# A change to a kernel

A Trainium2 kernel in raw Bass. Each change is traced through the code before it is run; then its result is given, and at the end why.

## The inputs

From the reference program:

~~~python
kernel_name = 'mk_lm_tower_d2_tok_ids512_r4_0eac89'
~~~

The reference program's inputs, by name, type and shape:

~~~text
x: int32 [8, 1024]
L0_tok_bin_embeddings: float32 [51, 128]
L0_tok_w1: float32 [1, 128]
L0_tok_b1: float32 [128]
L0_tok_w2: float32 [128, 128]
L0_tok_b2: float32 [128]
L0_attn_ln1_g: float32 [128]
L0_attn_ln1_b: float32 [128]
L0_attn_ln2_g: float32 [128]
L0_attn_ln2_b: float32 [128]
L0_attn_time_decay: float32 [128]
L0_attn_tm_q: float32 [1, 1, 128]
L0_attn_tm_k: float32 [1, 1, 128]
L0_attn_tm_v: float32 [1, 1, 128]
L0_attn_tm_g: float32 [1, 1, 128]
L0_attn_Wq: float32 [128, 128]
L0_attn_Wk: float32 [128, 128]
L0_attn_Wv: float32 [128, 128]
L0_attn_Wg: float32 [128, 128]
L0_attn_Wo: float32 [128, 128]
L0_attn_rms_scale: float32 [128]
L0_attn_W1: float32 [512, 128]
L0_attn_W2: float32 [128, 512]
L0_ffn_Wr: float32 [128, 8]
L0_ffn_W1: float32 [8, 128, 512]
L0_ffn_b1: float32 [8, 512]
L0_ffn_W2: float32 [8, 512, 128]
L0_ffn_b2: float32 [8, 128]
L1_attn_Lambda_re: float32 [128, 64]
L1_attn_Lambda_im: float32 [128, 64]
L1_attn_P: float32 [128, 64, 2]
L1_attn_B: float32 [128, 64, 2]
L1_attn_C: float32 [128, 64, 2]
L1_attn_D: float32 [128]
L1_attn_log_step: float32 [128]
L1_ffn_gate_w: float32 [4, 128]
L1_ffn_thr_w: float32 [1, 128]
L1_ffn_fc1_w: float32 [4, 128, 128]
L1_ffn_lora_A: float32 [4, 128, 16]
L1_ffn_lora_B: float32 [4, 16, 128]
L1_ffn_fc2_w: float32 [4, 128, 128]
~~~

## The kernel

This version passes the check below. Parts that the changes do not touch are left out, as marked.

~~~python
import numpy as np
import concourse.bass as bass
from concourse import mybir
from contextlib import ExitStack
F32 = mybir.dt.float32
I32 = mybir.dt.int32
U32 = mybir.dt.uint32
ALU = mybir.AluOpType
ACT = mybir.ActivationFunctionType
AX = mybir.AxisListType
P = 128
BATCH, SEQ, D = 8, 1024, 128
TILES = SEQ // P
NT = BATCH * TILES
# ... lines 15 to 27 left out
class Mem:
# ... lines 29 to 31 left out
    def sb(self, name, shape, dt=F32):
        return self.ctx.enter_context(self.nc.sbuf_tensor(f"{self.tag}_{name}", shape, dt))
    def ps(self, shape=(P, HALF)):
        bank = self.banks[:, self.used, 0:int(np.prod(shape[1:]))]
# ... lines 36 to 67 left out
def refine_root(nc, st, r, var, tmp):
    TT = nc.vector.tensor_tensor
    st.link(TT(tmp[:, :], r[:, :], r[:, :], ALU.mult))
    st.link(TT(tmp[:, :], tmp[:, :], var[:, :], ALU.mult))
    st.link(nc.vector.tensor_scalar(tmp[:, :], tmp[:, :], -0.5, 1.5, ALU.mult, ALU.add))
    st.link(TT(r[:, :], r[:, :], tmp[:, :], ALU.mult))
def merge_stats(nc, st, stats, mean, sq, var):
    nc.vector.tensor_tensor(mean, stats[:, :, 1], stats[:, :, 4], ALU.add)
    nc.vector.tensor_tensor(sq, stats[:, :, 1], stats[:, :, 4], ALU.subtract)
# ... lines 77 to 79 left out
    st.link(nc.vector.tensor_tensor(sq, sq, sq, ALU.mult))
    return nc.vector.scalar_tensor_tensor(out=var, in0=sq, scalar=0.25, in1=var, op0=ALU.mult, op1=ALU.add)
def row_stats(nc, k, stats, mean, rstd, tag):
    with ExitStack() as ctx:
        m = Mem(nc, ctx, tag, k["banks"])
        var, sq = m.sb("var", [P, NT]), m.sb("sq", [P, NT])
        s_dve, s_var, s_guess, s_act = m.sem("dve"), m.sem("var"), m.sem("guess"), m.sem("act")
        with nc.Block() as block:
            @block.vector
            def _(dve):
                st = Steps(dve, s_dve)
                merge_stats(nc, st, stats[:, :, :], mean[:, :], sq[:, :], var[:, :]).then_inc(s_var, 1)
                dve.wait_ge(s_guess, 1)
                refine_root(nc, st, rstd, var, sq)
# ... lines 94 to 98 left out
def load_constants(nc, w, k):
    with ExitStack() as ctx:
# ... lines 101 to 119 left out
        with nc.Block() as block:
# ... lines 121 to 138 left out
            def _(pool):
                nc.gpsimd.memset(k["ones"][:, :], 1.0).then_inc(s_id, 1)
# ... lines 141 to 145 left out
                nc.gpsimd.affine_select(out=k["ident"][:, :], in_=k["ones"][:, :], compare_op=ALU.is_equal,
# ... lines 147 to 161 left out
def embed_tokens(nc, w, k, H, stats):
    with ExitStack() as ctx:
# ... lines 164 to 192 left out
        with nc.Block() as block:
# ... lines 194 to 204 left out
            def _(pe):
# ... lines 206 to 212 left out
                def similarity(g, u):
                    pe.wait_ge(s_relu, g + 1)
                    after(pe, s_sub, g - 1)
                    for s in range(4):
                        ins = nc.tensor.matmul(psim[u][:, s, :], hT[u][:, P * s:P * s + P], simw[:, :], start=True, stop=True, skip_group_check=True)
# ... lines 218 to 225 left out
                def embed(g, u):
                    pe.wait_ge(s_pTc, g + 1)
                    after(pe, s_out, g - 1)
                    for s in range(2):
                        ins = nc.tensor.matmul(pe_[u][:, 2 * P * s:2 * P * s + 2 * P], pT[u][:, P * s:P * s + P], k["bins"][:, :],
                                               start=True, stop=True, skip_group_check=True)
# ... lines 232 to 273 left out
            def _(dve):
# ... lines 275 to 296 left out
                def weigh(g, u):
# ... lines 298 to 300 left out
                    st.link(nc.vector.reciprocal(inv[u][:, :], sm[u][:, :]))
# ... lines 302 to 319 left out
def constants(nc, m):
    k = {n: m.sb(n, [P, P]) for n in ("ident", "ones", "row0", "Wq", "Wk", "Wv", "Wg", "Wo")}
    k["banks"] = m.ctx.enter_context(nc.psum_tensor("banks", [P, 8, HALF], F32))
# ... lines 323 to 326 left out
    k["bins"] = m.sb("bins", [P, 2 * P])
    k["neg_half"] = m.sb("neg_half", [P, 16])
    k["cols"] = m.sb("cols", [P, 16])
    for j, n in enumerate(("b1", "ln1_g", "ln1_b", "ln2_g", "ln2_b", "time_decay", "rms", "tm_q", "tm_k", "tm_v", "tm_g")):
        k[n] = k["cols"][:, j:j + 1]
    return k
LEVELS = (64, 32, 16, 8, 4)
NL = len(LEVELS)
NEAR = LEVELS[-1]
UNIT = 2 * P
STEP = ((0, 2), (2, 5))
HEADS, DH = 4, 32
def attention_tables():
    see = np.zeros((P, NL, P), np.float32)
    for l, b in enumerate(LEVELS):
# ... lines 342 to 348 stand in the diff
    with ExitStack() as ctx:
        m = Mem(nc, ctx, "dst", k["banks"])
        var, sq, var2 = (m.sb(n, [P, NT]) for n in ("var", "sq", "var2"))
        s_dve, s_var, s_out = m.sem("dve"), m.sem("var"), m.sem("guess")
        s_act = m.sem("act")
        TT, TS = nc.vector.tensor_tensor, nc.vector.tensor_scalar
        with nc.Block() as block:
            @block.vector
            def _(dve):
                st = Steps(dve, s_dve)
                TT(mean[:, :], stats[:, :, 1], stats[:, :, 4], ALU.add)
                TT(sq[:, :], stats[:, :, 1], stats[:, :, 4], ALU.subtract)
                st.link(TT(var[:, :], stats[:, :, 2], stats[:, :, 5], ALU.add))
                TS(mean[:, :], mean[:, :], 0.5, None, ALU.mult)
                TS(var[:, :], var[:, :], 1.0 / D, None, ALU.mult)
                st.link(TT(sq[:, :], sq[:, :], sq[:, :], ALU.mult))
                st.link(nc.vector.scalar_tensor_tensor(out=var[:, :], in0=sq[:, :], scalar=0.25, in1=var[:, :], op0=ALU.mult, op1=ALU.add))
                TS(var2[:, :], var[:, :], 1e-5, None, ALU.add).then_inc(s_var, 1)
                dve.wait_ge(s_out, 1)
                refine_root(nc, st, rstd, var2, sq)
                st.link(TT(sq[:, :], rstd[:, :], rstd[:, :], ALU.mult))
                st.link(TT(sq[:, :], sq[:, :], var[:, :], ALU.mult))
                TS(var2[:, :], sq[:, :], 1e-5, None, ALU.add).then_inc(s_var, 1)
                dve.wait_ge(s_out, 2)
                refine_root(nc, st, rstd2, var2, sq)
# ... lines 374 to 378 left out
                    guess_root(nc, act, dst, var2, s_out, s_act, j)
def attention(nc, w, k, H, X2, mean, rstd, stats):
    with ExitStack() as ctx:
        m = Mem(nc, ctx, "at", k["banks"])
        rstd2 = m.sb("rstd2", [P, NT])
        double_stats(nc, k, stats, mean, rstd, rstd2)
        shift, shift2 = m.sb("shift", [P, NT]), m.sb("shift2", [P, NT])
        flat = lambda t: t[:, :, :].rearrange("p a b -> p (a b)")
        xn = m.sb("xn", [P, TILES, P])
        hs = m.sb("hs", [P, SEQ + 1])
        dk = m.sb("dk", [P, SEQ])
        xm = [m.sb(f"xm{j}", [P, SEQ]) for j in range(4)]
        q, kk = m.sb("q", [P, SEQ]), m.sb("k", [P, SEQ])
        sq = xm[0:2]
        z, qz = m.sb("z", [P, SEQ]), m.sb("qz", [P, SEQ])
# ... lines 394 to 400 stand in the diff
        vT, rg, dv = m.sb("vT", [P, SEQ]), m.sb("rg", [P, SEQ]), m.sb("dv", [P, SEQ])
# ... lines 402 to 408 stand in the diff
        state = m.sb("state", [P, TILES, P])
        kendT = m.sb("kendT", [P, TILES - 1, P])
        ssv, root = m.sb("ssv", [P, 16]), m.sb("root", [P, 16])
        rz = m.sb("rz", [P, TILES * HEADS])
        half = m.sb("half", [P, 16])
        PS = k["banks"]
        two_banks = lambda b, n=2 * HALF: PS[:, b:b + 2, :].rearrange("p a b -> p (a b)")[:, 0:n]
        S = {n: m.sem(n) for n in (
            "in lam ready shift xn res turned hs diff mix proj projc xvc ss ssv root rms rb qn exp "
            "v vT g vc01 vc23 vc4 kt u Zs rzb nearp nearc vsb vTsb gsb vcsb ktsb qk kend kc qc qin near1 near23 um state rz rg "
            "scoreA scoreB maskA maskB maskC av att wo x2 dveM dveO dveC dveF").split()}
        left = lambda t, h: t.rearrange("p (n s c) -> p n s c", s=2, c=h)[:, :, 0, :]
        right = lambda t, h: t.rearrange("p (n s c) -> p n s c", s=2, c=h)[:, :, 1, :]
        tiles = lambda t: t.rearrange("p (n t) -> p n t", t=P)
        blocks = lambda t: t.rearrange("p (n c) -> p n c", c=NEAR)
# ... lines 424 to 426 left out
        with nc.Block() as block:
            @block.sync
            def _(sp):
                for dst, src in ((see, "c_see"), (heads, "c_heads"), (pick, "c_pick"), (up, "c_up"), (down, "c_down")):
# ... lines 431 to 433 left out
            def _(pool):
                TT = nc.gpsimd.tensor_tensor
                def mix(b, first):
                    pool.wait_ge(S["hs"], 2 * b + 2)
                    if not first:
                        pool.wait_ge(S["kt"], b)
                    TT(dk[:, :], hs[:, 1:SEQ + 1], hs[:, 0:SEQ], ALU.subtract).then_inc(S["diff"], 1)
                    pool.wait_ge(S["ssv"], b + 1)
                    TT(root[:, :], ssv[:, :], half[:, :], ALU.pow).then_inc(S["root"], 1)
                def operands(b, first):
                    pool.wait_ge(S["exp"], 2 * b + 2)
                    TT(tiles(dk[:, :]), tiles(kk[:, :]), rpw[:, 1:P + 1].unsqueeze(1).broadcast_to([P, TILES, P]),
# ... lines 446 to 453 left out
                    TT(tiles(qin[:, :]), tiles(q[:, :]), pw[:, 1:P + 1].unsqueeze(1).broadcast_to([P, TILES, P]), ALU.mult).then_inc(S["qin"], 1)
# ... lines 455 to 464 left out
            def _(act):
                def new_tokens(b, first):
                    if not first:
                        act.wait_ge(S["turned"], 2 * b)
                    for t in range(TILES):
                        n = b * TILES + t
                        ins = nc.scalar.activation(xn[:, t, :], H[:, n, :], ACT.Identity, bias=shift2[:, bass.ds(n, 1)], scale=rstd2[:, bass.ds(n, 1)])
                    ins.then_inc(S["xn"], 1)
                def residual(b):
                    for t in range(TILES):
                        n = b * TILES + t
                        ins = nc.scalar.activation(X2[:, n, :], H[:, n, :], ACT.Identity, bias=shift[:, bass.ds(n, 1)], scale=rstd[:, bass.ds(n, 1)])
                    ins.then_inc(S["res"], 1)
                def keep_turned(b):
                    for j in range(2):
                        act.wait_ge(S["turned"], 2 * b + j + 1)
                        nc.scalar.activation(hs[:, 1 + HALF * j:1 + HALF * j + HALF], PS[:, 4 + j, :], ACT.Identity,
                                             bias=k["ln1_b"], scale=k["ln1_g"]).then_inc(S["hs"], 1)
                def keep_proj(b, a, first):
# ... lines 484 to 486 left out
                    for j in range(2):
                        c = slice(HALF * j, HALF * j + HALF)
                        act.wait_ge(S["proj"], 4 * b + 2 * (1 - a) + j + 1)
                        nc.scalar.copy((q, kk)[a][:, c], PS[:, PROJ[a][j], :])
                        nc.scalar.activation(sq[a][:, c], PS[:, PROJ[a][j], :], ACT.Square).then_inc(S["projc"], 1)
# ... lines 492 to 496 left out
                def exponential(b, j):
                    a = (q, kk)[j]
                    act.wait_ge(S["qn"], 4 * b + 2 * j + 2)
                    nc.scalar.activation(a[:, :], a[:, :], ACT.Exp, scale=k["rms"]).then_inc(S["exp"], 1)
                def operands(b, first, last):
# ... lines 502 to 510 left out
                    nc.scalar.activation(rg[:, :], two_banks(0), ACT.Tanh, scale=0.5).then_inc(S["gsb"], 1)
# ... lines 512 to 515 left out
                    nc.scalar.copy(flat(kendT), two_banks(2, P * (TILES - 1))).then_inc(S["ktsb"], 1)
# ... lines 517 to 520 left out
                def own_blocks(b, k_):
# ... lines 522 to 524 left out
                    for l in range(*STEP[0]):
                        h = LEVELS[l]
                        for s in range(P // h):
                            r, c = slice(h * s, h * s + h), slice(P * l + h * s, P * l + h * s + h)
                            ins = nc.scalar.copy(pm[0][r, :, c], PS[r, 0:HEADS, c])
# ... lines 530 to 565 left out
            def _(pe):
                mm = nc.tensor.matmul
                def turn(b, first):
                    pe.wait_ge(S["xn"], b + 1)
                    if not first:
                        pe.wait_ge(S["x2"], 2 * (b - 1))
                    for j in range(2):
                        for t in range(4):
                            ins = nc.tensor.transpose(PS[:, 4 + j, P * t:P * t + P], xn[:, 4 * j + t, :], k["ident"][:, :])
                        ins.then_inc(S["turned"], 1)
                def project(b):
                    for a in (1, 0):
                        pe.wait_ge(S["mix"], 4 * b + 2 - a)
                        for j in range(2):
                            if a == 0:
                                pe.wait_ge(S["hs"], 2 * b + j + 1)
                            mm(PS[:, PROJ[a][j], :], k[("Wq", "Wk")[a]][:, :], xm[a][:, HALF * j:HALF * j + HALF],
                               start=True, stop=True).then_inc(S["proj"], 1)
                def squares(b):
                    pe.wait_ge(S["projc"], 4 * b + 4)
# ... lines 586 to 597 stand in the diff
                        for t in range(4):
                            n = 4 * j + t
                            ins = nc.tensor.transpose(PS[:, RB[j], P * t:P * t + P], ssv[:, n:n + 1].broadcast_to([P, P]), k["ident"][:, :])
                        ins.then_inc(S["rb"], 1)
                def gather_out(b):
                    pe.wait_ge(S["att"], b + 1)
                    for t in range(TILES):
                        ins = mm(PS[:, 4 + t // 4, P * (t % 4):P * (t % 4) + P], dv[:, P * t:P * t + P], k["Wo"][:, :],
                                 start=True, stop=True, skip_group_check=True)
                    ins.then_inc(S["wo"], 1)
                def operands(b, first, last):
                    if not first:
                        pe.wait_ge(S["maskB"], KS // 2 * b)
                    for t in range(TILES):
                        ins = mm(PS[:, 2 + t // 4, P * (t % 4):P * (t % 4) + P], xm[2][:, P * t:P * t + P], k["Wv"][:, :],
                                 start=True, stop=True, skip_group_check=True)
                    ins.then_inc(S["v"], 1)
# ... lines 615 to 622 stand in the diff
                            ins = mm(PS[:, b0 + j, :], k[Wn][:, :], xm[x_][:, HALF * j:HALF * j + HALF], start=True, stop=True)
                        ins.then_inc(S[name], 1)
                    pe.wait_ge(S["xvc"], b + 1)
                    for name, b0, lo, hi, free in (("vc01", 2, 0, 2, "vsb"), ("vc23", 6, 2, 4, "vTsb"), ("vc4", 0, 4, 5, "gsb")):
                        pe.wait_ge(S[free], b + 1)
                        for l in range(lo, hi):
                            for g in range(UNITS):
                                ins = mm(PS[:, b0 + l - lo, P * g:P * g + P], xvc[:, l, P * g:P * g + P], k["Wv"][:, :],
                                         start=True, stop=True, skip_group_check=True)
                        ins.then_inc(S[name], 1)
                    pe.wait_ge(S["vcsb"], 3 * b + 1)
                    pe.wait_ge(S["kend"], b + 1)
                    for n in range(TILES - 1):
                        ins = nc.tensor.transpose(PS[:, 2 + n // 4, P * (n % 4):P * (n % 4) + P], dk[:, P * n:P * n + P], k["ident"][:, :])
                    ins.then_inc(S["kt"], 1)
                    if not last:
                        turn(b + 1, False)
                    pe.wait_ge(S["vcsb"], 3 * b + 2)
                    pe.wait_ge(S["qk"], b + 1)
                    for j in range(2):
                        ins = mm(PS[:, 6 + j, :], heads[:, :], near[0][:, HALF * j:HALF * j + HALF], start=True, stop=True)
                    ins.then_inc(S["nearp"], 1)
                    pe.wait_ge(S["vcsb"], 3 * b + 3)
                    pe.wait_ge(S["near1"], b + 1)
                    mm(PS[:, 0, :], heads[:, :], near[1][:, 0:HALF], start=True, stop=True)
                    mm(PS[:, 1, 0:n_near(1) - HALF], heads[:, :], near[1][:, HALF:n_near(1)], start=True, stop=True).then_inc(S["nearp"], 1)
                    pe.wait_ge(S["ktsb"], b + 1)
# ... lines 650 to 671 stand in the diff
                            ins = mm(PS[DH * h:DH * h + DH, 6 + t // 4, P * (t % 4):P * (t % 4) + P], rz[:, n:n + 1].broadcast_to([P, DH]),
                                     k["ident"][:, :], start=True, stop=True, skip_group_check=True)
                    ins.then_inc(S["rzb"], 1)
                def scores(k_, hs_, name):
                    g, (lo, hi) = k_ // 2, STEP[k_ % 2]
                    for l in range(lo, hi):
                        for h in hs_:
                            r = slice(DH * h, DH * h + DH)
                            ins = mm(PS[:, h, P * (l - lo):P * (l - lo) + P], kc[r, l, P * g:P * g + P], qc[r, l, P * g:P * g + P],
                                     start=True, stop=True, skip_group_check=True)
                    ins.then_inc(S[name], 1)
                def values(k_):
                    g, (lo, hi) = k_ // 2, STEP[k_ % 2]
                    dst = PS[:, 4 + g // 2, UNIT * (g % 2):UNIT * (g % 2) + UNIT]
                    for l in range(lo, hi):
                        later = right(dst, LEVELS[l])
                        for h in range(HEADS):
                            r = slice(DH * h, DH * h + DH)
                            ins = mm(later[r], vc[:, l, g, r], pm[k_ % 2][:, h, P * (l - lo):P * (l - lo) + P],
                                     start=False, stop=False, skip_group_check=True)
                    ins.then_inc(S["av"], 1)
                def core(b, first, last):
                    pe.wait_ge(S["kc"], b + 1)
                    pe.wait_ge(S["qc"], b + 1)
                    for k_ in range(KS):
# ... lines 697 to 700 left out
                                pe.wait_ge(S["mask" + name], KS // 2 * b + k_ // 2)
                            elif k_ == 0 and name == "B":
                                pe.wait_ge(S["um"], b + 1)
                            elif k_ == 0 and not last:
                                pe.wait_ge(S["projc"], 4 * b + 6)
                            scores(k_, hs_, "score" + name)
                        if k_ % 4 == 0:
                            if k_ == 0:
                                pe.wait_ge(S["qin"], b + 1)
                                pe.wait_ge(S["state"], b + 1)
                                if not last:
                                    pe.wait_ge(S["projc"], 4 * b + 8)
                                else:
                                    pe.wait_ge(S["x2"], 2 * b)
                            for n in range(k_, k_ + 4):
                                mm(PS[:, 4 + n // 4, P * (n % 4):P * (n % 4) + P], state[:, n, :], qin[:, P * n:P * n + P],
# ... lines 717 to 744 stand in the diff
                    operands(b, False, False)
                    core(b, False, False)
                operands(BATCH - 1, False, True)
                core(BATCH - 1, False, True)
                gather_out(BATCH - 1)
            @block.vector
            def _(dve):
                TT, TS, STT = nc.vector.tensor_tensor, nc.vector.tensor_scalar, nc.vector.scalar_tensor_tensor
                def mixed(b, j):
                    STT(out=xm[j][:, :], in0=dk[:, :], scalar=(k["tm_q"], k["tm_k"], k["tm_v"], k["tm_g"])[j], in1=hs[:, 0:SEQ],
                        op0=ALU.mult, op1=ALU.add).then_inc(S["mix"], 1)
                def mean_square(b):
                    dve.wait_ge(S["ss"], b + 1)
                    TS(ssv[:, :], PS[:, 6, 0:16], 1.0 / D, None, ALU.mult).then_inc(S["ssv"], 1)
                def root_mean(st, b):
                    dve.wait_ge(S["root"], b + 1)
                    st.link(TS(root[:, :], root[:, :], 1e-8, None, ALU.add))
                    nc.vector.reciprocal(ssv[:, :], root[:, :]).then_inc(S["rms"], 1)
                def scaled(b, a):
                    for j in (2 * a, 2 * a + 1):
                        t, c = (q, kk)[a], slice(HALF * (j % 2), HALF * (j % 2) + HALF)
                        dve.wait_ge(S["rb"], 4 * b + j + 1)
                        TT(t[:, c], t[:, c], PS[:, RB[j], :], ALU.mult).then_inc(S["qn"], 1)
                def finish(b):
                    st = Steps(dve, S["dveF"], b, 1)
                    dve.wait_ge(S["av"], KS * b + KS)
                    dve.wait_ge(S["rg"], b + 1)
                    st.link(TT(dv[:, :], dv[:, :], two_banks(4), ALU.add))
                    TT(dv[:, :], dv[:, :], rg[:, :], ALU.mult).then_inc(S["att"], 1)
                    st.close()
                def add_out(b):
                    dve.wait_ge(S["wo"], b + 1)
                    dve.wait_ge(S["res"], b + 1)
                    for j in range(2):
                        n = bass.ds(b * TILES + 4 * j, 4)
                        TT(X2[:, n, :], X2[:, n, :], PS[:, 4 + j, :].rearrange("p (a b) -> p a b", a=4), ALU.add).then_inc(S["x2"], 1)
                def out_stats(b):
                    dve.wait_ge(S["x2"], 2 * b + 2)
                    for t in range(TILES):
                        nc.vector.bn_stats(stats[:, b * TILES + t, :], X2[:, b * TILES + t, :])
# ... lines 785 to 790 left out
                def operands(b, first, last):
# ... lines 792 to 795 left out
                        finish(b - 1)
                    pair(1).then_inc(S["near1"], 1)
                    st.link(TT(qz[:, :], q[:, :], z[:, :], ALU.mult))
                    if not first:
                        add_out(b - 1)
                    pair(2)
                    pair(3).then_inc(S["near23"], 1)
                    for l, h in enumerate(LEVELS):
                        ins = TT(qc[:, l, :].rearrange("p (n c) -> p n c", c=h), right(q[:, :], h),
                                 pw[:, 0:h].unsqueeze(1).broadcast_to([P, SEQ // (2 * h), h]), ALU.mult)
                    ins.then_inc(S["qc"], 1)
                    dve.wait_ge(S["nearp"], 3 * b + 1)
                    dve.wait_ge(S["vTsb"], b + 1)
                    TT(dv[:, :], vT[:, :], two_banks(6), ALU.mult).then_inc(S["nearc"], 1)
                    dve.wait_ge(S["nearp"], 3 * b + 2)
# ... lines 811 to 816 stand in the diff
                    dve.wait_ge(S["um"], b + 1)
                    for n in range(1, TILES - 1):
                        ins = STT(out=state[:, n + 1, :], in0=state[:, n, :], scalar=pw[:, P:P + 1], in1=state[:, n + 1, :], op0=ALU.mult, op1=ALU.add)
                        if n < TILES - 2:
# ... lines 821 to 830 stand in the diff
                    TT(cut(2, tmp2), cut(2, PS[:, 6, :]), earlier(2), ALU.mult)
                    TT(cut(3, tmp3), cut(3, PS[:, 7, 0:n_near(3)]), earlier(3), ALU.mult).then_inc(S["nearc"], 1)
                    dve.wait_ge(S["nearc"], 3 * b + 3)
                    st.link(TT(later(2, dv[:, :]), later(2, dv[:, :]), cut(2, tmp2), ALU.add))
                    st.link(TT(later(3, dv[:, :]), later(3, dv[:, :]), cut(3, tmp3), ALU.add))
                def gate(b):
                    dve.wait_ge(S["rzb"], b + 1)
                    dve.wait_ge(S["gsb"], b + 1)
                    STT(out=rg[:, :], in0=rg[:, :], scalar=1.0, in1=two_banks(6), op0=ALU.add, op1=ALU.mult).then_inc(S["rg"], 1)
                def core(b, first, last):
                    stm = Steps(dve, S["dveM"], b + 1, 1)
                    stc = Steps(dve, S["dveC"], b, 2)
                    for k_ in range(KS):
                        lo, hi = STEP[1]
                        for name, h0, h1 in (("A", 0, 2), ("B", 2, HEADS)) if k_ % 2 else ():
                            dve.wait_ge(S["score" + name], KS * b + k_ + 1)
                            if k_ >= 2:
# ... lines 848 to 871 stand in the diff
                STT(out=shift[:, :], in0=mean[:, :], scalar=-1.0, in1=rstd[:, :], op0=ALU.mult, op1=ALU.mult)
                STT(out=shift2[:, :], in0=mean[:, :], scalar=-1.0, in1=rstd2[:, :], op0=ALU.mult, op1=ALU.mult).then_inc(S["shift"], 1)
                TS(lnl[:, 0:1], k["time_decay"], 80.0, None, ALU.min).then_inc(S["lam"], 1)
                dve.wait_ge(S["lam"], 2)
                TS(lnl[:, 0:1], lnl[:, 1:2], -1.0, -1e4, ALU.mult, ALU.max).then_inc(S["lam"], 1)
                dve.wait_ge(S["lam"], 4)
                dve.wait_ge(S["in"], 80)
                st0 = Steps(dve, S["dveM"], 0, 1)
                dve.wait_ge(S["diff"], 1)
                for j in (1, 0, 2, 3):
                    mixed(0, j)
                mean_square(0)
                root_mean(st0, 0)
                scaled(0, 0)
                scaled(0, 1)
# ... lines 887 to 901 left out
def mlp(nc, w, k, H, X2, mean, rstd, stats, acc, load_next, next_loads):
    with ExitStack() as ctx:
# ... lines 904 to 917 left out
        with nc.Block() as block:
# ... lines 919 to 966 left out
            def _(pe):
# ... lines 968 to 978 left out
                def down(g, u):
                    pe.wait_ge(s_gelu, 4 * g + 4)
                    after(pe, s_out, g - 1)
                    for t in range(4):
                        for f in range(4):
                            ins = nc.tensor.matmul(po[u][:, t, :], hid[u][:, f, P * t:P * t + P], k["W2T"][:, f, :],
                                                   start=(f == 0), stop=(f == 3), skip_group_check=True)
# ... lines 986 to 994 left out
def moe_tables():
    n = np.arange(P)
    same = (n[:, None] % EXPERTS == n[None, :] % EXPERTS).astype(np.float32)
    ahead = same * (n[:, None] // EXPERTS < n[None, :] // EXPERTS)
    nt = np.zeros((P, 2 * NT), np.float32)
    nt[:, 0:NT] = np.arange(NT)
    nt[:, NT:] = np.arange(P)[:, None]
    io = np.zeros((P, P), np.float32) + np.arange(P, dtype=np.float32)
    return {"c_same": same, "c_ahead": ahead.astype(np.float32), "c_ids": nt, "c_iota": io}
# ... lines 1004 to 1096 left out
def moe_select(nc, w, k, rows, rt, ssm, HX, LM):
    with ExitStack() as ctx:
# ... lines 1099 to 1121 left out
        s_S, s_Sc, s_act2, s_dve5 = two("S"), two("Sc"), m.sem("act2"), m.sem("dve5")
# ... lines 1123 to 1126 left out
        with nc.Block() as block:
# ... lines 1128 to 1135 left out
            def _(pe):
# ... lines 1137 to 1139 left out
                nc.tensor.matmul(pa[:, P:P + 4], mxr[:, :, :].rearrange("p a b -> p (a b)"), k["ones"][0:1, 0:4],
# ... lines 1141 to 1148 left out
                def sums(i, u):
                    pe.wait_ge(s_R[u], i + 1)
                    pe.wait_ge(s_Sc[u % 2], 2 * i + u // 2)
                    for q in range(LQ):
                        ins = nc.tensor.matmul(ps[u % 2][:, q, :], R[u][:, P * q:P * q + P], W2[:, i * 4 + u, :, :].rearrange("p a b -> p (a b)"),
                                               start=True, stop=True, skip_group_check=True)
# ... lines 1155 to 1204 left out
            def _(dve):
# ... lines 1206 to 1216 left out
                def share():
                    dve.wait_ge(s_pe, 3)
                    st.link(nc.vector.reciprocal(inv[:, :], pa[:, 0:1]))
# ... lines 1220 to 1252 left out
                s6.link(nc.vector.tensor_tensor_scan(scan[:, :], k["ones"][:, 0:1].broadcast_to([P, HALF]), eq[:, :], 0.0, ALU.mult, ALU.add))
# ... lines 1254 to 1257 left out
                s6.link(nc.vector.tensor_tensor_scan(scan[:, :], k["ones"][:, 0:1].broadcast_to([P, HALF]), mask[:, :], 0.0, ALU.mult, ALU.add))
# ... lines 1259 to 1277 left out
def moe_experts(nc, w, k, rows, acc, rt, y, s_scatter, ssm, HX, LM, fwds, done, outer):
# ... lines 1279 to 1283 left out
    with ExitStack() as ctx:
# ... lines 1285 to 1307 left out
        with nc.Block() as block:
# ... lines 1309 to 1416 left out
            def _(pe):
# ... lines 1418 to 1443 left out
                def down(e):
                    u = e % 2
                    for h in range(2):
                        pe.wait_ge(s_gelu, 8 * e + 4 * h + 4)
                        after(pe, s_out, 2 * e + h - 1)
                        for t in range(4):
                            for f in range(4):
                                nc.tensor.matmul(po[h][:, t, :], hid[h][:, f, P * t:P * t + P], W2[u][:, f, :],
                                                 start=(f == 0), stop=False, skip_group_check=True)
                            ins = nc.tensor.matmul(po[h][:, t, :], k["row0"][:, :], b2[u][:, :], start=False, stop=True, skip_group_check=True)
# ... lines 1454 to 1476 left out
def ffn(nc, w, k, H, mean, rstd, out, raw, Ar):
    with ExitStack() as ctx:
# ... lines 1479 to 1498 left out
        (s_xn, s_turned, s_xT, s_fc1, s_hid, s_low, s_lowc, s_gate, s_gatec, s_exp, s_weight, s_wide, s_wT, s_wl, s_o, s_y, s_dve2) = (m.sem(n) for n in (
            "xn", "turned", "xT", "fc1", "hid", "low", "lowc", "gate", "gatec", "exp", "weight", "wide", "wT", "wl", "o", "y", "dve2"))
# ... lines 1501 to 1503 left out
        with nc.Block() as block:
            @block.tensor
            def _(pe):
# ... lines 1507 to 1512 left out
                for e in range(FEXP):
                    ins = nc.tensor.matmul(pw[SLOT * e:SLOT * e + SLOT, 0:D], BT[:, e, :], fc2T[:, e, :], start=True, stop=True, skip_group_check=True)
# ... lines 1515 to 1527 left out
        with nc.Block() as block:
            @block.vector
            def _(dve):
# ... lines 1531 to 1544 left out
                def weigh(g, u):
# ... lines 1546 to 1551 left out
                    st.link(nc.vector.reciprocal(t_, t_))
# ... lines 1553 to 1557 left out
                    st.link(nc.vector.reciprocal(t_, t_))
# ... lines 1559 to 1585 left out
            def _(pool):
                for g, u, first, last, lead in pairs(pool, G):
                    pool.wait_ge(s_weight, g + 1)
                    nc.gpsimd.tensor_tensor(wide[u][:, :, :].rearrange("p t (e r) -> p (t e) r", e=FEXP),
                                            spread(ex[u][:, :, :].rearrange("p t e -> p (t e)"), SLOT),
                                            spread(k["ones"][:, 0:4 * FEXP], SLOT), ALU.mult).then_inc(s_wide, 1)
# ... lines 1592 to 1622 left out
            def _(pe):
# ... lines 1624 to 1634 left out
                def gate(g, u):
                    after(pe, s_gatec, g)
                    for t in range(4):
                        ins = nc.tensor.matmul(pg[:, t, :], xT[u][:, P * t:P * t + P], gw[:, :], start=True, stop=True, skip_group_check=True)
                    ins.then_inc(s_gate, 1)
                def ranks(g, u):
                    pe.wait_ge(s_hid, FEXP * g + FEXP)
                    after(pe, s_lowc, g)
                    for e in range(FEXP):
                        ins = nc.tensor.matmul(pl[SLOT * e:SLOT * e + SLOT, :], A[:, e, :], hid[u][:, e, :], start=True, stop=True, skip_group_check=True)
# ... lines 1645 to 1651 left out
                def output(g, u):
                    pe.wait_ge(s_wl, g + 1)
                    after(pe, s_y, g - 1)
                    for t in range(4):
                        ins = nc.tensor.matmul(po[u][:, t, :], low[u][:, P * t:P * t + P], M[:, :], start=True, stop=True, skip_group_check=True)
                    ins.then_inc(s_o, 1)
                turn(0, 0)
                for g, u, first, last, lead in pairs(pe, G):
# ... lines 1660 to 1664 left out
                    gate(g, u)
# ... lines 1666 to 1681 left out
C8 = float(np.sqrt(0.5))
def roots():
    return np.array([[2 * (P * (q % 2) + p) + q // 2 for p in range(P)] for q in range(LQ)])
def freqs():
    f = [8 * np.arange(P), 4 + 8 * np.arange(P)]
    for f1 in (1, 2, 3):
        f += [f1 + 8 * np.arange(P), f1 + 8 * np.arange(P, 2 * P)]
    return np.array(f)
def ssm_tables():
    l = roots()
    tau = np.tan(np.pi * l / SEQ)
    t = np.arange(SEQ // 2)
    ang = 2 * np.pi * ((l[:, :, None] * t) % SEQ) / SEQ
    wt = np.where(l == 0, 0.5, 1.0)[:, :, None] / SEQ
    tau_cols = np.concatenate([tau.T, (tau ** 2).T, -tau.T], 1)
    halves = np.zeros((P, 4))
# ... lines 1698 to 1702 left out
    for c in range(NF):
        for wt_ in range(2):
            tt = np.arange(P) + P * wt_
            a = 2 * np.pi * ((tt[:, None] * F[c][None, :]) % n) / n
            C, S = np.cos(a), np.sin(a)
            mats = [C, -S] + ([-C] if c in COMPLEX else [])
            g = np.full(P, 2.0 / n)
# ... lines 1710 to 1714 left out
            if c == 0:
                IC, IS = (np.cos(a) * g).T, (-np.sin(a) * g).T
                IS[0, :] = (-1.0) ** tt / n
            inv += [IC, IS] + ([-IS] if c in COMPLEX else [])
    f32 = lambda a: np.ascontiguousarray(a, dtype=np.float32)
    return {"c_tau2": f32(np.tile((tau.reshape(-1) ** 2), (P, 1))), "c_tau": f32(tau_cols), "c_halves": f32(halves),
            "c_kcos": f32((np.cos(ang) * wt).transpose(1, 0, 2)), "c_ksin": f32((-np.sin(ang) * wt).transpose(1, 0, 2)),
            "c_alt": f32(((-1.0) ** np.arange(P))[None] / SEQ),
            "c_fwd": f32(np.array(fwd).transpose(1, 0, 2)), "c_inv": f32(np.array(inv).transpose(1, 0, 2))}
# ... lines 1724 to 1747 left out
def ssm_weights(nc, k, b, m, bank_a, bank_b):
# ... lines 1749 to 1757 left out
    def on_pe(pe):
# ... lines 1759 to 1769 left out
        for a in range(2):
            ins = nc.tensor.matmul(bank_a[0:1, 1, 64 * a:64 * a + 64], halves[:, 2 + a:3 + a], WW[:, 2, 0, 0, :], start=True, stop=True, skip_group_check=True)
# ... lines 1772 to 1822 left out
def ssm_combine(nc, b, HX, LM, m, s_k):
# ... lines 1824 to 1828 left out
    tmp = [LM[:, 2 + j // 4, j % 4, :].rearrange("p (u a b) -> p u a b", u=2, a=2) for j in range(8)]
# ... lines 1830 to 1832 left out
    a0, a1, a2, a3, a4, a5, a6, a7 = (x[:, :, :, :] for x in tmp)
# ... lines 1834 to 1842 left out
    def combine(dve, st, v, part):
# ... lines 1844 to 1850 left out
        if part in (1, 2):
            u, q = pair[part - 1]
            pick = lambda X, c: X[u].rearrange("p h (v c) -> p v c h", c=2)[:, :, c, :]
            STT(out=KP[u][:, 0, 0], in0=pick(B, 1), scalar=NT_(q), in1=pick(A, 0), op0=MUL, op1=ALU.add)
            STT(out=KP[u][:, 0, 1], in0=pick(B, 0), scalar=T(q), in1=pick(A, 1), op0=MUL, op1=ALU.add)
            STT(out=KP[u][:, 1, 0], in0=pick(B, 1), scalar=T(q), in1=pick(A, 0), op0=MUL, op1=ALU.add)
            st.link(STT(out=KP[u][:, 1, 1], in0=pick(B, 0), scalar=NT_(q), in1=pick(A, 1), op0=MUL, op1=ALU.add))
# ... lines 1858 to 1872 left out
        if part == 5:
            nc.vector.reciprocal(a5, a5)
# ... lines 1875 to 1897 left out
def ssm_finish(nc, w, k, Kt, odd, b, H, acc, stats, rt, y, s_scatter, waves, done):
    Drow, alt, PQ, p512 = (b[n] for n in ("Drow", "alt", "PQ", "p512"))
    with ExitStack() as ctx:
# ... lines 1901 to 1907 left out
        with nc.Block() as block:
# ... lines 1909 to 1920 left out
            def _(pe):
                pe.wait_ge(done["waves"], 32)
                for v in range(2):
                    for t in range(4):
                        c = slice(P * t, P * t + P)
                        dst = (pc, pd)[v][:, c]
                        for q in (2 * v, 2 * v + 1):
                            nc.tensor.matmul(dst, waves[:, 0, q, c], PQ[:, q, 0, :], start=(q == 2 * v), stop=False, skip_group_check=True)
                            ins = nc.tensor.matmul(dst, waves[:, 1, q, c], PQ[:, q, 1, :], start=False, stop=(q == 3), skip_group_check=True)
                        if v == 0:
                            nc.tensor.matmul(dst, alt[:, :], p512[:, :], start=False, stop=True, skip_group_check=True)
# ... lines 1932 to 1945 left out
def ssm_convolve(nc, w, k, H, X2, mean, rstd, Kt, stats, fwds, load_next, next_loads):
    with ExitStack() as ctx:
# ... lines 1948 to 1986 left out
        def forward(c, dst, nb):
            a, b = inputs[c]
            terms = [(0, a), (1, b)] if b else [(0, a)]
            for part in range(2):
                n = 0
                for h in range(2):
                    for j, name in terms:
                        ins = nc.tensor.matmul(dst(part), fwd(at[c, h] + part + j), Y[name][:, h * nb * P:(h + 1) * nb * P],
                                               start=(n == 0), stop=(n == 2 * len(terms) - 1), skip_group_check=True)
# ... lines 1996 to 1999 left out
        with nc.Block() as block:
# ... lines 2001 to 2007 left out
            def _(pe):
# ... lines 2009 to 2012 left out
                def back(i):
                    pe.wait_ge(s_prod, NF * i + NF)
                    for j, (cs_, kind) in enumerate(results):
# ... lines 2016 to 2019 left out
                        for h in range(2):
                            n = 0
                            for c in cs_:
                                for src, mat in (((0, 0), (1, 1)), ((0, 2), (1, 0)))[kind]:
                                    ins = nc.tensor.matmul(pz[j % 4][:, W_ * h:W_ * h + W_], inv[:, at[c, h] + mat, :], YF[:, c, src, :],
                                                           start=(n == 0), stop=(n == 2 * len(cs_) - 1), skip_group_check=True)
# ... lines 2026 to 2064 left out
            def _(dve):
# ... lines 2066 to 2072 left out
                def normalise(i):
                    for b in range(NB):
                        for t in range(TILES):
                            n = (i * NB + b) * TILES + t
# ... lines 2077 to 2101 left out
                def outputs(i, part, s3):
# ... lines 2103 to 2132 left out
                    if part in (6, 7):
                        for j in (0, 1) if part == 6 else (2, 3):
                            y = (z0, y2, z4, y6)[j]
                            for b in range(NB):
                                dst = H[:, bass.ds((i * NB + b) * TILES + 2 * j, 2), :]
                                ins = TT(dst, dst, y.rearrange("p (w b h) -> p w b h", w=2, b=NB)[:, :, b, :], ADD)
                        if part == 7:
                            s3.link(ins)
                            for n in range(NB * TILES):
                                ins = nc.vector.bn_stats(stats[:, i * (NB * TILES) + n, :], H[:, i * (NB * TILES) + n, :])
# ... lines 2143 to 2157 left out
def tower(nc, w, out):
# ... lines 2159 to 2161 left out
    with ExitStack() as ctx:
# ... lines 2163 to 2173 left out
        LM = m.sb("LM", [P, 4, 4, HALF])
# ... lines 2175 to 2199 left out
def kernel(**inputs):
# ... lines 2201 to 2206 left out
    for name, a in {**inputs, **tables()}.items():
        a = _np.ascontiguousarray(a)
        arrays[f"in_{name}"] = a
        args[name] = nc.dram_tensor(f"in_{name}", a.shape, _mybir.dt.from_np(a.dtype), kind="ExternalInput").ap()
# ... lines 2211 to 2214 left out
~~~

## The check

Each version is built for the chip and then run in the instruction-level simulator with its race detector on. The run must end, and the outputs must be finite and agree with the reference within bounds. A version can fail by a data race, a semaphore race, a deadlock, NaN or inf, wrong values, a read of memory that it has not written, or a refusal by the build. The simulator fills memory that was never written with NaN and refuses most reads of bytes that still belong to an earlier tile. The race detector takes semaphore waits and drains, with what follows from them, as order. Queue order serves between TensorE's matmuls and transposes, except in the row-tile case below; on another engine it does not order a compute instruction's write after an earlier compute instruction's read, whatever the distance. It also counts as data races, when nothing orders them, two engines on one PSUM bank and 32-partition quadrant, reads included; two matmuls from different row tiles of one tiling mode into one bank and quadrant; and two Pool instructions in which different Q7 cores both read or both write the same 16 partitions, the cores being counted from each operand's start partition. A wait on an engine's compute instruction covers its earlier compute instructions. Most reads of SBUF or PSUM bytes last written under another tensor's name are refused, padding included.

## Change 1, to the kernel above

~~~diff
--- before.py
+++ after.py
@@ -342,7 +342,7 @@
         for c in range(P):
             see[c // b * b:c // b * b + b, l, c] = 1.0
     blk = np.kron(np.eye(HEADS, dtype=np.float32), np.ones((DH, DH), np.float32))
-    pick = 2 * np.kron(np.eye(HEADS, dtype=np.float32), np.ones((DH, 1), np.float32))
+    pick = np.tile(2 * np.kron(np.eye(HEADS, dtype=np.float32), np.ones((DH, 1), np.float32)), (1, P // HEADS))
     up = np.tile(np.arange(P + 1, dtype=np.float32), (P, 1))
     return {"c_see": see.reshape(P, NL * P), "c_heads": blk, "c_pick": pick, "c_up": up, "c_down": up[:, ::-1].copy()}
 def double_stats(nc, k, stats, mean, rstd, rstd2):
@@ -394,7 +394,7 @@
         n_near = lambda d: SEQ // NEAR * (NEAR - d)
         near = [xm[0][:, :], xm[1][:, 0:n_near(1)], z[:, 0:n_near(2)], z[:, n_near(2):n_near(2) + n_near(3)]]
         tmp = xm[3][:, 0:n_near(1)]
-        tmp2, tmp3 = hs[:, 1:1 + n_near(2)], hs[:, 1 + n_near(2):1 + n_near(1)]
+        tmp2, tmp3 = tmp[:, 0:n_near(2)], tmp[:, n_near(2):n_near(1)]
         v = m.sb("v", [P, TILES, P])
         xvc = m.sb("xvc", [P, NL, SEQ // 2])
         vc = m.sb("vc", [P, NL, SEQ // UNIT, P])
@@ -402,7 +402,7 @@
         kc, qc = m.sb("kc", [P, NL, SEQ // 2]), m.sb("qc", [P, NL, SEQ // 2])
         qin = m.sb("qin", [P, SEQ])
         pm = [m.sb(f"pm{s}", [P, HEADS, (hi - lo) * P]) for s, (lo, hi) in enumerate(STEP)]
-        see, heads, pick = m.sb("see", [P, NL * P]), m.sb("heads", [P, P]), m.sb("pick", [P, HEADS])
+        see, heads, pick = m.sb("see", [P, NL * P]), m.sb("heads", [P, P]), m.sb("pick", [P, P])
         up, down = m.sb("up", [P, P + 1]), m.sb("down", [P, P + 1])
         pw, rpw = m.sb("pw", [P, P + 1]), m.sb("rpw", [P, P + 1])
         lnl = m.sb("lnl", [P, 2])
@@ -586,12 +586,14 @@
                     for j in range(2):
                         for t in range(TILES):
                             n = 8 * j + t
-                            ins = mm(PS[:, 6, n:n + 1], sq[j][:, P * t:P * t + P], k["ones"][:, 0:1],
+                            ins = mm(PS[:, 6, n:n + P], sq[j][:, P * t:P * t + P], k["ones"][:, :],
                                      start=True, stop=True, skip_group_check=True)
                     ins.then_inc(S["ss"], 1)
-                def roots(b, a):
+                def roots(b, a, first):
                     if a == 0:
                         pe.wait_ge(S["rms"], b + 1)
+                        if not first:
+                            pe.wait_ge(S["rg"], b)
                     else:
                         pe.wait_ge(S["qn"], 4 * b + 2)
                     for j in (2 * a, 2 * a + 1):
@@ -615,8 +617,6 @@
                     for name, b0, Wn, x_ in (("vT", 6, "Wv", 2), ("g", 0, "Wg", 3)):
                         if name == "vT":
                             pe.wait_ge(S["qn"], 4 * b + 4)
-                            if not first:
-                                pe.wait_ge(S["rg"], b)
                         elif not first:
                             gather_out(b - 1)
                         for j in range(2):
@@ -650,22 +650,23 @@
                     for n in range(TILES - 1):
                         ins = mm(PS[:, 2 + n // 4, P * (n % 4):P * (n % 4) + P], kendT[:, n, :], v[:, n, :], start=True, stop=True, skip_group_check=True)
                     ins.then_inc(S["u"], 1)
+                    pe.wait_ge(S["nearc"], 3 * b + 1)
+                    pe.wait_ge(S["near23"], b + 1)
+                    for t in range(TILES):
+                        ins = mm(PS[:, 6, HEADS * t:HEADS * t + P], qz[:, P * t:P * t + P], pick[:, :], start=True, stop=True, skip_group_check=True)
+                    ins.then_inc(S["Zs"], 1)
                     pe.wait_ge(S["nearc"], 3 * b + 2)
                     if not last:
                         project(b + 1)
                 def last_pairs(b):
-                    pe.wait_ge(S["near23"], b + 1)
+                    pe.wait_ge(S["rz"], b + 1)
                     mm(PS[:, 6, :], heads[:, :], near[2], start=True, stop=True)
                     mm(PS[:, 7, 0:n_near(3)], heads[:, :], near[3], start=True, stop=True).then_inc(S["nearp"], 1)
-                def weight_sums(b):
-                    pe.wait_ge(S["nearc"], 3 * b + 3)
-                    for t in range(TILES):
-                        ins = mm(PS[:, 6, HEADS * t:HEADS * t + HEADS], qz[:, P * t:P * t + P], pick[:, :], start=True, stop=True, skip_group_check=True)
-                    ins.then_inc(S["Zs"], 1)
                 def spread_sums(b, last):
-                    pe.wait_ge(S["rz"], b + 1)
                     if not last:
-                        pe.wait_ge(S["qn"], 4 * b + 8)
+                        pe.wait_ge(S["ssv"], b + 2)
+                    else:
+                        pe.wait_ge(S["nearc"], 3 * b + 3)
                     for t in range(TILES):
                         for h in range(HEADS):
                             n = HEADS * t + h
@@ -717,28 +718,23 @@
                                    start=(n % 4 == 0), stop=False, skip_group_check=True)
                         if k_:
                             values(k_ - 1)
+                        if k_ == 0:
+                            last_pairs(b)
                         if k_ == 1 and not last:
+                            pe.wait_ge(S["nearc"], 3 * b + 3)
                             squares(b + 1)
                         if k_ == 2:
-                            if not last:
-                                pe.wait_ge(S["ssv"], b + 2)
-                            last_pairs(b)
-                        if k_ == 3:
-                            weight_sums(b)
-                        if k_ == 4:
-                            pe.wait_ge(S["rz"], b + 1)
+                            spread_sums(b, last)
                         if k_ in (4, 5) and not last:
-                            roots(b + 1, k_ - 4)
-                        if k_ == 6:
-                            spread_sums(b, last)
+                            roots(b + 1, k_ - 4, False)
                     pe.wait_ge(S["maskA"], KS // 2 * (b + 1))
                     pe.wait_ge(S["maskB"], KS // 2 * (b + 1))
                     values(KS - 1)
                 turn(0, True)
                 project(0)
                 squares(0)
-                roots(0, 0)
-                roots(0, 1)
+                roots(0, 0, True)
+                roots(0, 1, True)
                 operands(0, True, False)
                 core(0, True, False)
                 with pe.Fori(1, BATCH - 1) as b:
@@ -811,6 +807,10 @@
                     TT(cut(1, tmp), cut(1, two_banks(0, n_near(1))), earlier(1), ALU.mult).then_inc(S["nearc"], 1)
                     dve.wait_ge(S["nearc"], 3 * b + 2)
                     st.link(TT(later(1, dv[:, :]), later(1, dv[:, :]), cut(1, tmp), ALU.add))
+                    if not last:
+                        dve.wait_ge(S["diff"], b + 2)
+                        mixed(b + 1, 1)
+                        mixed(b + 1, 0)
                     dve.wait_ge(S["u"], b + 1)
                     TT(state[:, 1:TILES, :], two_banks(2, P * (TILES - 1)).rearrange("p (n c) -> p n c", c=P),
                        heads[:, :].unsqueeze(1).broadcast_to([P, TILES - 1, P]), ALU.mult).then_inc(S["um"], 1)
@@ -821,10 +821,8 @@
                             st.link(ins)
                         else:
                             ins.then_inc(S["state"], 1)
-                    if not last:
-                        dve.wait_ge(S["diff"], b + 2)
-                        mixed(b + 1, 1)
-                        mixed(b + 1, 0)
+                    dve.wait_ge(S["Zs"], b + 1)
+                    nc.vector.reciprocal(rz[:, :], PS[:, 6, 0:TILES * HEADS]).then_inc(S["rz"], 1)
                     st.close()
                 def last_near(st, b):
                     dve.wait_ge(S["nearp"], 3 * b + 3)
@@ -848,24 +846,23 @@
                                 dve.wait_ge(S["av"], KS * b + k_ - 1)
                             TT(pm[1][:, h0:h1, :], PS[:, h0:h1, 0:(hi - lo) * P],
                                see[:, P * lo:P * hi].unsqueeze(1).broadcast_to([P, h1 - h0, (hi - lo) * P]), ALU.mult).then_inc(S["mask" + name], 1)
-                        if k_ == 0 and not last:
-                            mixed(b + 1, 2)
-                            mixed(b + 1, 3)
+                        if k_ == 0:
+                            if not last:
+                                mixed(b + 1, 2)
+                            last_near(stc, b)
+                            if not last:
+                                mixed(b + 1, 3)
                         if k_ == 2:
                             if not last:
                                 mean_square(b + 1)
                             if not first:
                                 out_stats(b - 1)
                         if k_ == 3:
-                            last_near(stc, b)
-                        if k_ == 4:
-                            dve.wait_ge(S["Zs"], b + 1)
-                            nc.vector.reciprocal(rz[:, :], PS[:, 6, 0:TILES * HEADS]).then_inc(S["rz"], 1)
-                            if not last:
-                                root_mean(stm, b + 1)
+                            gate(b)
+                        if k_ == 4 and not last:
+                            root_mean(stm, b + 1)
                         if k_ in (5, 6) and not last:
                             scaled(b + 1, k_ - 5)
-                    gate(b)
                     stc.close()
                 nc.vector.memset(hs[:, 0:1], 0.0)
                 nc.vector.memset(state[:, 0, :], 0.0)
~~~

### Trace

1. The diff, in order.
- `pick` table: [P, 4] becomes [P, 128], the four columns repeated. The SBUF `pick` follows.
- `tmp2`, `tmp3`: from `hs` to `xm[3]` columns 0:512 and 512:768.
- `squares` and the weight sums: 128-column outputs in bank 6 instead of 1 and 4.
- `roots` gains `first` and the `rg` wait; the `vT` matmuls lose theirs.
- Weight sums move into PE `operands` after `u`. `last_pairs` moves to k_=0 and waits `rz`. `spread_sums` moves to k_=2 with new waits. `squares` waits `nearc`.
- DVE: `mixed(b+1,1)` and `mixed(b+1,0)` go before `um`; `rz` goes into `operands`; `last_near` to k_=0 before `mixed(b+1,3)`; `gate` to k_=3.

2. `pick`. `np.tile(..., (1, P // HEADS))` gives (128, 128), with column c carrying head c%4. For t=0 the matmul writes columns 0:128; for t=1 columns 4:132; for t=7 columns 28:156. Columns 4t:4t+4 are last written by matmul t and hold heads 0..3 of tile t. 156 is within the bank's 512 fp32. `start=True` overwrites, and TensorE matmuls start and complete in program order, as the Trainium skill's TensorE page says, so the later value stands. Growth is 496 bytes per partition.

3. `squares`. n = 8j+t runs 0..15 and the output is `PS[:, 6, n:n + P]`, ending at 143. Column n is last written by matmul n, and all its columns equal the row sum because `memset(k["ones"][:, :], 1.0)` covers all 128 columns. `mean_square` reads 0:16. The values are right.

4. `tmp2`/`tmp3` in `xm[3]`. n_near(1)=768, n_near(2)=512, n_near(3)=256, so the shapes match. Does the write into `tmp2` race with the read of `tmp` in `operands`? That read is `st.link(TT(later(1...), ..., cut(1, tmp), ALU.add))`, and a link is the passing code's completion step between dependent DVE instructions. Does `mixed(b+1, 3)` overwrite `tmp3` under a read? The reads in `last_near` are both linked, and `mixed(b+1, 3)` follows. The first trip has the same order. PE reads `xm[3]` for `g` before `vc4`, which is before `nearp` 3b+2, and DVE waits for that before writing `tmp`. No overlap remains.

5. `mixed(b+1,1)` and `(b+1,0)` earlier. They write `xm[1]` and `xm[0]`. Their readers are the near matmuls, `nearp` 3b+1 and 3b+2, both already waited. Source `dk` needs `diff` b+2, waited. Mix counts keep the order 1, 0, 2, 3, so 4b+5 is `xm[1]` and 4b+6 is `xm[0]`, as `project(b+1)` expects.

6. Can the earlier `diff` wait deadlock? Pool `mix(b+1)` needs `kt` b+1 and `hs` 2b+4. PE issues `kt`, then `turn(b + 1, False)`, before `u`; turn waits `x2` 2b, given by `add_out(b-1)` earlier on DVE. Nothing printed in this chain needs `um` or `state`. The intermediate Pool and ACT waits are partly left out and unchanged, so they are not guessed at.

7. Project's banks. `PROJ` is left out. The waits `projc` 4b+6 before scores A (banks 0 and 1) and 4b+8 before the state products (banks 4 and 5) agree with K in 0,1 and Q in 4,5. PE waits `nearc` 3b+2 for banks 0,1 and `hs` for 4,5. Bank 2,3, read by `um`, is guarded by `pe.wait_ge(S["um"], b + 1)` before scores B.

8. Weight sums in bank 6, b=0: PE waits `nearc` 1, so DVE's read of banks 6,7 is complete; `near23` 1 follows the linked `qz`. DVE waits `Zs` 1, reads columns 0:32 and increments `rz`. PE's `last_pairs` waits `rz` 1 before bank 6; bank 7 is free since `nearc` 1. The next `qz` write, on b+1, comes after DVE's wait on `Zs`. The next `rz` write comes after `gate(b)` waited `rzb`, which completes PE's reads. A single owner at each point.

9. Bank 6 in `core`, middle trip b=3 (nearc from 9, KS=8). k_=0: `last_pairs` increments `nearp` to 12; DVE reads 6,7 and brings `nearc` to 12. k_=1: PE waits `nearc` 12, then `squares(4)`. DVE k_=2: waits `ss` 5, reads bank 6, `ssv` 5. PE k_=2: `spread_sums` waits `ssv` b+2 = 5, writes 6,7. DVE k_=3: `gate` waits `rzb` 4, reads, `rg` 4. PE k_=4: `roots(4,0,False)` waits `rg` 4, so the argument b+1 makes the value right. `RB` is left out; even if it names 6,7, that wait closes it. The removed `rg` wait before `vT` is implied: PE has already passed it in `roots`, and `vT` still waits `qn` 4b+4.

10. Progress through core. PE k_=0 waits `state`, then `rz`; both come from DVE `operands`, which needs, among others, `u` and `Zs`, issued by PE before core. DVE k_=0 waits `nearp` 3b+3, which PE issues at k_=0. DVE k_=1 needs scores 1, then k_=2 needs `ss`. PE k_=2 passes scores and `values(1)` on DVE's k_=1 masks and then waits `ssv`. DVE k_=3 masks need scores 3 and `av` 8b+2; PE's `values(1)` gives the latter at k_=2. PE k_=4 waits `rms`, from DVE k_=4 via Pool's `root`, after `ssv`. PE k_=5 waits `qn` 4b+6, from DVE k_=5, whose masks need scores 5 and `av` 8b+4, both issued before. DVE k_=6 waits `rb` from PE k_=5. There is no cycle.

11. Last trip, b=7: no `squares` or `roots`. `spread_sums` waits `nearc` 24, so bank 6,7 reads are done; `rz` was waited at `last_pairs`. First trip: `roots(0, a, True)` skips `rg`, and nothing has used the banks for a gate.

12. `dk` and `hs` under `mixed(b+1,3)`, now after `last_near`: Pool's next `dk` write waits `exp` 2b+4, which needs `qn` from DVE `scaled`, after the mix. The next `hs` write follows `turn(b+2)`, later still on PE. The moved `q` and `kk` overwrites by ACT in `keep_proj(b+1)`: `qz` and `qc` precede the mix increments on DVE; the remaining waits there are left out.

13. `last_near` adds into `dv` after the linked `later(1)` add; its two links fit `Steps(dve, S["dveC"], b, 2)`. `finish(b)` reads `dv` and `rg` after `rg` b+1. `root_mean` keeps its single link in `stm`.

14. Weighing: no fault was followed to a failure. The riskiest new access is the reuse of bank 6 through Zs, near, squares, spread and roots; it is closed by `rz`, `nearc` 3b+3, `ssv` b+2, `rzb` and `rg` in turn. The residual doubt is in unprinted ACT and Pool waits. The forecast is a pass.

Verdict before the run: it passes the check (chance of passing: 84 in 100).

### Result

The version passed the check. It also gave the right result on a Trainium2 chip.

## Why change 1 passed

A near version failed with a data race:

~~~text
RaceCondition: Single-core race (core 0)
WRITE(at_hs) without proper synchronization with prior op READ(at_hs) which is DVE instruction #281, but this WRITE is only synchronized with DVE instructions through #280.
Prior Instruction I-2638 : DVE TensorScalarPtr out=[dt.float32@at_xm2_set:[[1024, 128], [1, 1024]]] in=[dt.float32@at_dk_set:[[1024, 128], [1, 1024]], dt.float32@all_cols_set+9:[[16, 128], [1, 1]], dt.float32@at_hs_set:[[1025, 128], [1, 1024]]] op0=AluOpType.mult reverse0=False op1=AluOpType.add reverse1=False apply_transpose=False is_tensor_scalar_addr=False is_scalar_tensor_tensor=True is_tensor_tensor_scan=False negate_second_output=False  update:S[at_mix]++1
[cut]
~~~

From that version to this one:

~~~diff
--- before.py
+++ after.py
@@ -395,5 +395,5 @@
         near = [xm[0][:, :], xm[1][:, 0:n_near(1)], z[:, 0:n_near(2)], z[:, n_near(2):n_near(2) + n_near(3)]]
         tmp = xm[3][:, 0:n_near(1)]
-        tmp2, tmp3 = hs[:, 1:1 + n_near(2)], hs[:, 1 + n_near(2):1 + n_near(1)]
+        tmp2, tmp3 = tmp[:, 0:n_near(2)], tmp[:, n_near(2):n_near(1)]
         v = m.sb("v", [P, TILES, P])
         xvc = m.sb("xvc", [P, NL, SEQ // 2])
~~~

The moved `last_near` was the easiest place to break. DVE now runs it at k_=0, directly after `mixed(b + 1, 2)`, which reads `hs[:, 0:SEQ]`. PE's `last_pairs` now waits only for `rz`, issued before that mix, so DVE's wait on `nearp` 3b+3 does not cover the mix.

The near version kept `tmp2, tmp3` in `hs`. Its message names the mix (out `at_xm2`, in `at_hs`) as DVE #281, with a later write of `at_hs` synchronized only through #280. The writer is not printed, but the two versions differ only in where `tmp2` and `tmp3` lie, so it is one of the two multiplies in `last_near` that write them. The deciding rule is from the stated check: outside TensorE, queue order does not order a compute instruction's write after an earlier compute instruction's read.

Here `tmp2, tmp3 = tmp[:, 0:n_near(2)], tmp[:, n_near(2):n_near(1)]` puts the scratch in `xm[3]`. Its earlier reader is the linked `later(1, ...)` add. PE's `g` reads are covered by `nearp` 3b+2. `mixed(b + 1, 3)`, the next writer of `xm[3]`, was moved behind the two linked adds.

In the kernel before the change, scratch in `hs` was safe. `last_pairs` followed `pe.wait_ge(S["ssv"], b + 2)`, and that count comes from `mean_square(b + 1)`, after the mixes. The near version on a chip: not run.

The trace in hindsight. The forecast was right. Step 4 decided it: it traced `tmp2`/`tmp3` in `xm[3]` against the linked adds, the `g` reads and `mixed(b+1, 3)`.

The trace never said why the scratch had to leave `hs`. Step 12 considered only Pool and ACT as later writers under the mixes. Step 14 placed the greatest risk in bank 6, whose chain recounts correctly: `rz` b+1, `nearc` 3b+3, `ssv` b+2, `rzb`, `rg` b+1.

Step 7 inferred `PROJ` from waits, step 9 left `RB` open, and steps 6 and 12 rested partly on left-out Pool and ACT lines. The pass settles these for the check, and the chip gave the right result.

To carry over. When a DVE step that writes scratch is moved up behind another DVE instruction reading the same buffer, check whether the wait before the write still descends from an increment issued at or after that read.
